# A change to a kernel

A Trainium2 kernel in raw Bass. Each change is traced through the code before it is run; then its result is given, and at the end why.

## The inputs

From the reference program:

~~~python
kernel_name = 'mk_decoder_postln_d1_seqx_r4_7557f7'
~~~

The reference program's inputs, by name, type and shape:

~~~text
x: float32 [16, 128, 1024]
ctx_4096: float32 [16, 128, 1024]
L0_attn_w_q: float32 [1024, 1024]
L0_attn_w_k: float32 [1024, 1024]
L0_attn_w_v: float32 [1024, 1024]
L0_attn_w_out: float32 [1024, 1024]
L0_xattn_weight: float32 [128, 128, 3]
L0_ffn_w_gate: float32 [2752, 1024]
L0_ffn_w_up: float32 [2752, 1024]
L0_ffn_w_down: float32 [1024, 2752]
~~~

## The kernel

This version passes the check below. Parts that the changes do not touch are left out, as marked.

~~~python
from contextlib import ExitStack
import numpy as np
import concourse.bass as bass
from concourse import mybir
P = 128
B, S, D = 16, 128, 1024
H, HD = 16, 64
KT = D // P
I = 2752
IT = -(-I // P)
HALF = 512
WCH = 16
CW = D * I // WCH // P
# ... lines 14 to 17 left out
FIT = 2.0 ** 14
FOLD = 2.0 ** -21
# ... lines 20 to 28 left out
U8 = mybir.dt.uint8
AX_X = mybir.AxisListType.X
# ... lines 31 to 36 stand in the diff
    eng.nop(nofuse=True)
class Steps:
    def __init__(self, eng, sem):
        self.eng, self.sem, self.start, self.turn, self.n = eng, sem, 0, 0, 0
    def done(self, ins):
        ins.then_inc(self.sem, 1)
        self.n += 1
        return self.n
    def wait(self, n):
        self.eng.wait_ge(self.sem, self.start + self.turn + n)
# ... lines 47 to 55 left out
def decoder(nc, x, xT_in, ctx, wqT, wkT, wvT, woT, w_ffn, conv_w, cos, sin, causal, ident, out):
    x1_dram = nc.dram_tensor("x1_scratch", (B, S, D), F32, kind="Internal").ap()
    sim_dram = nc.dram_tensor("sim_scratch", (B, 3, PITCH), F32, kind="Internal").ap()
    tern_dram = nc.dram_tensor("ternary_scratch", (3 * WCH, P, CW), U8, kind="Internal").ap()
    with ExitStack() as stack:
        def sb(name, shape, dt):
            return stack.enter_context(nc.sbuf_tensor(name, shape, dt))
        def sem(name):
            return stack.enter_context(nc.semaphore(name))
        ps = stack.enter_context(nc.psum_tensor("ps", [P, 8, HALF], F32))
        idf = sb("idf", [P, P], F32)
        idb = sb("idb", [P, P], BF16)
        expo = sb("expo", [P, 2, 9], F32)
        wsc = sb("wsc", [P, 3], F32)
        magic = sb("magic", [P, 1], F32)
        weights = sb("weights", [P, 4 * KT + 2, D], F32)
        w_parts = weights[:, 0:4 * KT].rearrange("p j n -> p (j n)").bitcast(F16) \
# ... lines 73 to 99 left out
        wsq = sb("wsq", [P, 4, KT], F32)
        wnorm = sb("wnorm", [P, 4, 4], F32)
        wboth = sb("wboth", [P, 2], F32)
        cosb = sb("cosb", [P, HD], F32)
        sinb = sb("sinb", [P, 2, HD // 2], F32)
# ... lines 105 to 111 stand in the diff
        q = sb("q", [P, D], F32)
        k = sb("k", [P, D], F32)
        v = sb("v", [P, D], F32)
# ... lines 115 to 118 left out
        prob = sb("prob", [P, 2, 4, P], F32)
# ... lines 120 to 124 left out
        sq = sb("sq", [P, 9, P], F32)
# ... lines 126 to 132 left out
        tern = sb("tern", [P, 2, CW], FP8)
# ... lines 134 to 150 left out
        rstd2 = sb("rstd2", [P, 2], F32)
        const_in = sem("const_in")
# ... lines 153 to 159 stand in the diff
        x_max = sem("x_max")
        x_max_all = sem("x_max_all")
        x_scale = sem("x_scale")
        parts_high = sem("parts_high")
        parts_ready = sem("parts_ready")
        set_up = sem("set_up")
        x_loaded = sem("x_loaded")
# ... lines 167 to 177 left out
        pj_full = [sem("pj_full0"), sem("pj_full1")]
        pj_free = [sem("pj_free0"), sem("pj_free1")]
        roped = sem("roped")
# ... lines 181 to 184 left out
        prob_ready = sem("prob_ready")
        pv_full = sem("pv_full")
# ... lines 187 to 196 left out
        dve_steps, pool_steps = sem("dve_steps"), sem("pool_steps")
# ... lines 198 to 230 left out
            return b * 4 + j
        def pj_uses(n, j):
# ... lines 233 to 239 stand in the diff
                if between is not None and mode == "cut":
                    between()
                body(lo, mode, True, True)
                with eng.Fori(lo + 1, hi) as b:
                    if steps is not None:
                        steps.loop(b - (lo + 1), per[mode])
                    body(b, mode, True, True)
                if steps is not None:
                    steps.end_loop(hi - (lo + 1), mode)
# ... lines 249 to 251 left out
        @block.sync
        def _(sp):
# ... lines 254 to 269 stand in the diff
                    for row in range(3):
                        lo, hi = (-(-max(P * r - kk, 0) // 3) for r in (row, row + 1))
                        for at, to in ((lo, lo + 32), (lo + 32, hi)):
                            sp.dma_start(sims[kk][at:to], sim_dram[bass.ds(n, 1), row, 0:D].broadcast_to([to - at, D])) \
                                .then_inc(sims_loaded[kk], 16)
            def load_x1(n):
                sp.dma_start(x1p[:, 1:D + 1], x1_dram[bass.ds(n, 1)].rearrange("o s d -> s (o d)")).then_inc(x1_loaded, 16)
            def turn(b, mode, has_next, has_next2):
# ... lines 278 to 291 left out
                if has_next2:
                    sp.wait_ge(parts_ready, b + 2)
                    sp.dma_start(x_in[:], xT_in[bass.ds(b + 2, 1)].rearrange("o p n -> p (o n)")).then_inc(x_loaded, 16)
                sp.wait_ge(ctx_squared, b)
                sp.wait_ge(ctx_mult, b)
                row = ctx[bass.ds(b, 1)].rearrange("o (p j) c -> p (o j) c", j=8)
                sp.dma_start(ctx9[:, 0:8], row).then_inc(ctx_loaded, 16)
                sp.dma_start(ctx9[0:P - 1, 8:9], row[1:P, 0:1]).then_inc(ctx_loaded, 16)
                def residual_load():
                    sp.dma_start(xres, x[bass.ds(b, 1)].rearrange("o s d -> s (o d)")).then_inc(xres_loaded, 16)
                first = isinstance(b, int) and b == 0
                if not first:
                    sp.wait_ge(x1_stored, b * 16)
                    residual_load()
                if not has_next:
                    for m, w8m in enumerate((gate8, up8)):
                        src = tern_dram[m * WCH:(m + 1) * WCH].rearrange("r p n -> (r p n)").rearrange("(k p n) -> p k n", p=P, n=I)
                        for t in (0, 4):
                            sp.dma_start(w8m[:, t:t + 4].bitcast(U8), src[:, t:t + 4]).then_inc(ffn_in, 16)
                    src = tern_dram[2 * WCH:3 * WCH].rearrange("r p n -> (r p n)").rearrange("(i n) -> i n", n=D)
                    full = (IT - 1) * P
                    src_t = src[0:full].rearrange("(k p) n -> p k n", p=P)
                    for lo, hi in ((0, 7), (7, 14), (14, IT - 1)):
                        sp.dma_start(down8[:, lo:hi].bitcast(U8), src_t[:, lo:hi]).then_inc(ffn_in, 16)
                    sp.dma_start(down8[0:I - full, IT - 1].bitcast(U8), src[full:I]).then_inc(ffn_in, 16)
                if has_next and not has_next2:
                    for w in range(2):
                        sp.wait_ge(pj_full[w], pj_uses(B - 1, 5) + 1)
                        sp.wait_ge(tern_stored[w], 16 * 3 * WCH // 2)
                    load_x1(0)
                    sp.wait_ge(roped, 4 * B)
                    sp.dma_start(convw, conv_w).then_inc(convw_in, 16)
                    sp.wait_ge(parts_ready, B)
                    load_sims(0)
                if mode != "plain":
                    for c in range(2, SUMS if mode == "sum" else CUTS):
                        if mode == "cut":
                            w_store(c - 2)
                        w_load(c)
                    if mode == "cut":
                        w_store(CUTS - 2)
                        w_store(CUTS - 1)
                if first:
                    sp.wait_ge(w_split, 4 * KT)
                    residual_load()
                if not has_next:
                    sp.wait_ge(weighed, 3)
                    load_sims(1)
                    sp.wait_ge(pair_free[0], 1)
                    load_x1(1)
                sp.wait_ge(sims_ready, b + 1)
                for j, row in ((0, 1), (1, 2), (1, 0)):
                    off = 1 if row == 0 else 0
                    dst = sim_dram[bass.ds(b, 1), row, off:off + D].rearrange("o (p t) -> p (o t)", t=8)
                    sp.dma_start(dst, cosines[:, j]).then_inc(sims_stored, 16)
# ... lines 347 to 366 left out
        def _(pe):
# ... lines 368 to 373 left out
            def product(bank, partsT, weights, half):
                for t in range(KT):
                    for a, w in ((0, 0), (0, 1), (1, 0)):
                        ins = nc.tensor.matmul(ps[:, bank], partsT[:, a, t], weights[:, t, w, half * HALF:(half + 1) * HALF],
                                               start=(t == 0 and a + w == 0), stop=(t == KT - 1 and a == 1))
                return ins
            def qkv(n, j):
                m, half = ((0, 0), (1, 0), (0, 1), (1, 1), (2, 0), (2, 1))[j]
# ... lines 382 to 385 left out
            def conv(n, uses):
                if not (isinstance(uses, int) and uses == 0):
                    pe.wait_ge(pair_free[0], uses)
                for kk in range(3):
                    pe.wait_ge(conv_ready, n * 3 + (kk + 1))
                    for a, w in ((0, 0), (0, 1), (1, 0)):
                        for c in range(2):
                            ins = nc.tensor.matmul(ps[:, c], convw_parts[:, w, kk], conv_parts[:, kk, a, c * HALF:(c + 1) * HALF],
                                                   start=(kk == 0 and a + w == 0), stop=(kk == 2 and a == 1))
                ins.then_inc(pair_full[0], 1)
            def xq_T(n, uses):
                pe.wait_ge(xq_ready, n + 1)
                if not (isinstance(uses, int) and uses == 0):
                    pe.wait_ge(pair_free[1], uses)
                bank = ps[:, 2].bitcast(BF16)
# ... lines 401 to 419 stand in the diff
                        qkv(b + 1, j)
                def qk_T(u):
                    pe.wait_ge(roped, 4 if isinstance(b, int) and b == 0 else b * 4 + (2 * u + 2))
                    transposes(tr_pair(b, u), [s[:, (4 * u + t) * P:(4 * u + t + 1) * P] for s in (q, k) for t in range(4)])
                def scores(u):
# ... lines 425 to 427 left out
                    for t in range(4):
                        for r in range(2):
                            ins = nc.tensor.matmul(ps[:, SC + r, t * P:(t + 1) * P], qkT[64 * r:64 * r + 64, 0, t],
# ... lines 431 to 435 left out
                def pv(u):
# ... lines 437 to 441 left out
                    for t in range(4):
                        for r in range(2):
                            h = 8 * u + 2 * t + r
                            ins = nc.tensor.matmul(ps[64 * r:64 * r + 64, OB + u, t * P:(t + 1) * P], v[:, h * HD:(h + 1) * HD],
# ... lines 446 to 456 left out
                if not has_next:
                    pe.wait_ge(convw_ready, 1)
                    for c in range(2):
# ... lines 460 to 467 stand in the diff
                if isinstance(b, int) and b == 0:
                    pe.wait_ge(w_split, KT * 4)
                if not has_next:
                    pe.wait_ge(pair_free[0], 1)
                for c in range(2):
                    pe.wait_ge(pj_free[c], pj_out(b))
# ... lines 474 to 482 stand in the diff
                for c, (at, n) in enumerate(CHUNKS):
                    w = c % 2
                    pe.wait_ge(pair_free[w], i * 4 + (1 + c // 2))
                    apart(pe)
                    for a, w8m in enumerate((gate8, up8)):
                        for t in range(KT):
                            ins = nc.tensor.matmul(ps[:, 2 * w + a, 0:n], xqT[:, t], w8m[:, t, at:at + n],
                                                   start=(t == 0), stop=(t == KT - 1))
                    ins.then_inc(pair_full[w], 1)
# ... lines 492 to 495 left out
                for u, (lo, hi) in enumerate(HT_USES):
# ... lines 497 to 501 left out
                    for t in range(lo, hi):
                        ins = nc.tensor.transpose(bank[:, (t - lo) * P:(t - lo + 1) * P], hq[:, t * P:(t + 1) * P], idb[:])
# ... lines 504 to 506 left out
                for t in range(IT):
# ... lines 508 to 513 left out
                    for c in range(2):
                        ins = nc.tensor.matmul(ps[:, AC + c], hT[:, t], down8[:, t, c * HALF:(c + 1) * HALF],
                                               start=(t == 0), stop=(t == IT - 1))
                ins.then_inc(acc_full, 1)
            for c in range(2):
                pe.wait_ge(pj_free[c], pj_out(B - 1) + 1)
# ... lines 520 to 525 left out
        def _(act):
            def copy_bank(w, pair, dst):
                act.wait_ge(tr_full[w], pair + 1)
# ... lines 529 to 541 stand in the diff
                    .then_inc(x_rounded, 1)
# ... lines 543 to 548 stand in the diff
            def conv_high_part(n, kk):
                act.wait_ge(weighed, n * 3 + (kk + 1))
                if not (isinstance(n, int) and n == 0 and kk == 0):
# ... lines 552 to 560 stand in the diff
                        nc.scalar.activation(wch[:, c % 2], wch[:, c % 2], ACT.Abs,
                                             accum_out=abs_part[:, bass.ds(b * SUMS + c, 1)]).then_inc(wch_free[c % 2], 1)
                def exps(u):
                    for r in range(2):
                        act.wait_ge(max_ready, b * 4 + (2 * u + r + 1))
                        for t in range(4):
                            h = 8 * u + 2 * t + r
                            ins = nc.scalar.activation(prob[:, r, t], prob[:, r, t], ACT.Exp, scale=undo[:, 0, 0:1],
                                                       bias=negmax[:, r, t:t + 1], accum_out=rowsum[:, h:h + 1])
                        ins.then_inc(exp_ready, 1)
                def oT_high_part(u):
                    if u == 0:
                        act.wait_ge(pj_full[1], b * 4 + 3)
                    act.wait_ge(pv_full, b * 2 + (u + 1))
                    if u == 0 and isinstance(b, int) and b == 0:
                        act.wait_ge(w_split, 4 * KT)
                    nc.scalar.copy(oT[:, 0, 4 * u:4 * u + 4], ps[:, OB + u].rearrange("p (t n) -> p t n", n=P)) \
                        .then_inc(oT_high, 1)
# ... lines 579 to 584 stand in the diff
                for w in range(2):
# ... lines 586 to 588 left out
                    conv_high_part(0, 1)
# ... lines 590 to 605 stand in the diff
                abs_chunk(3)
# ... lines 607 to 615 stand in the diff
                    v_chunk(b + 1, 0)
                if has_next2:
                    high_x(b + 2)
                if has_next:
                    v_chunk(b + 1, 1)
                abs_chunk(6)
                abs_chunk(7)
            def square(n):
                m, t = n // KT, n % KT
# ... lines 625 to 646 stand in the diff
                    w = c % 2
                    act.wait_ge(pair_full[w], i * 4 + (2 + c // 2))
                    nc.scalar.activation(silu[:, w, 0:n], ps[:, 2 * w, 0:n], ACT.Silu, scale=xscale[:, 1:2]) \
# ... lines 650 to 663 left out
        def _(dve):
            st = Steps(dve, dve_steps)
            def rope(n, j):
                dve.wait_ge(pj_full[j % 2], pj_uses(n, j) + 1)
                dve.wait_ge(roped, n * 4 + j)
                src = ps[:, PJ + j % 2]
                nc.vector.scalar_tensor_tensor(out=rope_c[:].rearrange("p (h d) -> p h d", d=HD),
                                               in0=src.rearrange("p (h d) -> p h d", d=HD), scalar=FOLD,
                                               in1=cosb[:].unsqueeze(1).broadcast_to([P, 8, HD]), op0=ALU.mult, op1=ALU.mult)
                src = src.rearrange("p (h i e) -> p e h i", i=HD // 2, e=2)
                dst = rope_s[:].rearrange("p (h i e) -> p e h i", i=HD // 2, e=2)
                for e in range(2):
                    ins = nc.vector.scalar_tensor_tensor(out=dst[:, e], in0=src[:, 1 - e], scalar=FOLD,
                                                         in1=sinb[:, e].unsqueeze(1).broadcast_to([P, 8, HD // 2]),
                                                         op0=ALU.mult, op1=ALU.mult)
                ins.then_inc(pj_free[j % 2], 1)
# ... lines 680 to 689 stand in the diff
                st.wait(s)
                s = st.done(power(xfit[:, 2:3], xfit[:, 1:2]))
                st.wait(s)
                s = st.done(nc.vector.reciprocal(xfit[:, 3:4], xfit[:, 2:3]))
                st.wait(s)
                nc.vector.tensor_scalar(xfit[:, 4:5], xfit[:, 3:4], FIT, None, ALU.mult).then_inc(x_scale, 1)
                s = st.done(nc.vector.tensor_scalar(xfit[:, 5:6], xfit[:, 2:3], 1.0 / FIT / FOLD, None, ALU.mult))
                st.wait(s)
            def x_undo(slot):
                st.done(nc.vector.scalar_tensor_tensor(out=undo[:, slot, 0:1], in0=xfit[:, 5:6], scalar=xfit[:, 5:6],
                                                       in1=wboth[:, 0:1], op0=ALU.mult, op1=ALU.mult))
                s = st.done(nc.vector.tensor_scalar(undo[:, slot, 1:2], xfit[:, 5:6], wboth[:, 1:2], None, ALU.mult))
                st.wait(s)
# ... lines 703 to 710 stand in the diff
                nc.vector.reduce_sum(abs_sum[:, 0:3], abs_part[:].rearrange("p (m c) -> p m c", m=3), AX_X).then_inc(abs_done, 1)
                dve.wait_ge(abs_summed, 1)
                s = st.done(nc.vector.tensor_scalar(wsc[:], abs_all[:, 0:3], 1.0 / (D * I), EPS_Q, ALU.mult, ALU.max))
                st.wait(s)
                for a, half in enumerate((0.5, -0.5)):
# ... lines 716 to 718 left out
            def scale_steps(src, scale):
                st.wait(st.done(nc.vector.tensor_reduce(amax[:, 0:1], src, AX_X, ALU.max, apply_absolute_value=True)))
                st.wait(st.done(nc.vector.tensor_scalar(amax[:, 1:2], amax[:, 0:1], EPS_Q, 1.0 / 127.0, ALU.max, ALU.mult)))
# ... lines 722 to 764 left out
            def scale_x(norms):
                st.wait(st.done(norm_out(x2n, norms)))
                scale_steps(x2n, xscale[:, 0:1])
                nc.vector.tensor_scalar(xscale[:, 1:3], wsc[:, 0:2], amax[:, 1:2], None, ALU.mult).then_inc(xs_ready, 1)
            def integers_x(n):
                dve.wait_ge(x_rounded, n + 1)
                nc.vector.tensor_scalar(xq, xrnd, MAGIC, 127.0, ALU.subtract, ALU.min).then_inc(xq_ready, 1)
            def xqT_out(uses):
                dve.wait_ge(pair_full[1], uses + 1)
                nc.vector.tensor_scalar(xqT, ps[:, 2].bitcast(BF16).rearrange("p (t n) -> p t n", n=P), -128.0, None,
                                        ALU.max).then_inc(pair_free[1], 1)
            def split_w(m, tiles):
                for t in tiles:
                    n = KT * m + t
# ... lines 779 to 794 stand in the diff
                        dve.wait_ge(wch_free[(c + 1) % 2], wch_uses(b, mode, c + 1))
# ... lines 796 to 817 left out
                def normalise(u):
                    for r in range(2):
                        dve.wait_ge(exp_ready, b * 4 + (2 * u + r + 1))
                        sums = slice(8 * u + r, 8 * u + 8, 2)
                        st.wait(st.done(nc.vector.reciprocal(rinv[:, sums], rowsum[:, sums])))
                        nc.vector.tensor_tensor(prob[:, r], prob[:, r], rinv[:, sums].unsqueeze(2).broadcast_to([P, 4, P]),
                                                ALU.mult).then_inc(prob_ready, 1)
                def oT_low_part(u):
                    dve.wait_ge(oT_high, b * 2 + (u + 1))
                    nc.vector.tensor_tensor(oT[:, 1, 4 * u:4 * u + 4], ps[:, OB + u].rearrange("p (t n) -> p t n", n=P),
                                            oT[:, 0, 4 * u:4 * u + 4], ALU.subtract).then_inc(oT_ready, 1)
                last = not has_next
                if has_next:
                    rope(b + 1, 0)
# ... lines 832 to 859 stand in the diff
                    norm_sums(x2n)
# ... lines 861 to 868 stand in the diff
                    scale_x(1)
                dve.wait_ge(ctx_mult, b + 1)
                nc.vector.reduce_sum(dot[:], sq[:, 0:8], AX_X).then_inc(dots_ready, 1)
                if last:
# ... lines 873 to 878 stand in the diff
                cut_chunk(4)
                if has_next2:
                    x_undo(2)
                    low_x(b + 2)
                dve.wait_ge(xres_loaded, b * 16 + 16)
                for c in range(2):
                    if c == 1 and not has_next:
                        xqT_out(0)
                    dve.wait_ge(pj_full[c], pj_out(b) + 1)
                    half = xres[:, c * HALF:(c + 1) * HALF]
# ... lines 889 to 900 left out
                if has_next:
                    st.wait(st.done(nc.vector.tensor_copy(undo[:, 0], undo[:, 1])))
                if has_next2:
                    s = st.done(nc.vector.tensor_copy(undo[:, 1], undo[:, 2]))
# ... lines 905 to 908 left out
                nc.vector.tensor_scalar(rstd[:, 0:1], mv[:, 1:2], EPS_LN, None, ALU.add).then_inc(var_ready, 1)
# ... lines 910 to 925 stand in the diff
            nc.vector.memset(ctx9[96:128, 8:9], 0.0)
            dve.wait_ge(const_in, 64)
# ... lines 928 to 969 stand in the diff
                    at, n = CHUNKS[c]
                    dve.wait_ge(pair_free[c % 2], i * 4 + (2 + c // 2))
                    return st.done(nc.vector.tensor_reduce(hmax[:, c:c + 1], hbuf[:, at:at + n], AX_X, ALU.max,
                                                           apply_absolute_value=True))
                for c, (at, n) in enumerate(CHUNKS):
                    w = c % 2
                    dve.wait_ge(silu_ready, i * len(CHUNKS) + (c + 1))
                    nc.vector.scalar_tensor_tensor(out=hbuf[:, at:at + n], in0=ps[:, 2 * w + 1, 0:n], scalar=xscale[:, 2:3],
                                                   in1=silu[:, w, 0:n], op0=ALU.mult, op1=ALU.mult).then_inc(pair_free[w], 1)
# ... lines 979 to 1024 left out
        def _(pool):
            st = Steps(pool, pool_steps)
            def rope_add(n, j):
                pool.wait_ge(pj_free[j % 2], pj_uses(n, j) + 1)
                if isinstance(n, int) and n == 0:
                    dst = (q, k)[j // 2][:, j % 2 * HALF:(j % 2 + 1) * HALF]
                else:
                    dst = (q, k)[j % 2][:, j // 2 * HALF:(j // 2 + 1) * HALF]
                    pool.wait_ge(tr_full[j % 2], tr_pair(n - 1, j // 2) + 1)
                nc.gpsimd.tensor_tensor(dst, rope_c[:], rope_s[:], ALU.add).then_inc(roped, 1)
            def x_all(n):
                pool.wait_ge(x_max, n + 1)
                if not (isinstance(n, int) and n == 0):
# ... lines 1038 to 1049 stand in the diff
            def copy_x2(n):
                pool.wait_ge(xs_ready, n + 1)
                apart(pool)
                nc.gpsimd.tensor_copy(x2c[:], x2n).then_inc(x2_copied, 1)
            def turn(b, mode, has_next, has_next2):
# ... lines 1055 to 1059 left out
                nc.gpsimd.tensor_tensor(sq[:, 0:8], ctx9[:, 0:8], ctx9[:, 1:9], ALU.mult).then_inc(ctx_mult, 1)
                if not has_next:
# ... lines 1062 to 1067 stand in the diff
                    rope_add(b + 1, 3)
                pool.wait_ge(dots_ready, b + 1)
# ... lines 1070 to 1082 left out
                if has_next and not has_next2:
                    pool.wait_ge(sims_ready, b + 1)
                    for w in range(2):
                        pool.wait_ge(pj_full[w], pj_uses(B - 1, 5) + 1)
                    st.wait(st.done(nc.gpsimd.memset(down8[64:P, IT - 1], 0.0)))
                    nc.gpsimd.memset(x1p[:, 0:1], 0.0).then_inc(set_up2, 1)
                    nc.gpsimd.memset(x1p[:, D + 1:D + 2], 0.0).then_inc(set_up2, 1)
                    pool.wait_ge(set_up2, 2)
                    pool.wait_ge(conv_max, 1)
                    nc.gpsimd.partition_all_reduce(cfit[:, 1:2], cfit[:, 0:1], P, RMAX).then_inc(conv_max_all, 1)
                pool.wait_ge(var_ready, b + 1)
                nc.gpsimd.tensor_tensor(rstd[:, 1:2], rstd[:, 0:1], expo[:, 0, 0:1], ALU.pow).then_inc(rstd_ready, 1)
# ... lines 1095 to 1111 stand in the diff
            copy_x2(0)
            with pool.Fori(0, B - 1) as i:
# ... lines 1114 to 1147 left out
~~~

## The check

Each version is built for the chip and then run in the instruction-level simulator with its race detector on. The run must end, and the outputs must be finite and agree with the reference within bounds. A version can fail by a data race, a semaphore race, a deadlock, NaN or inf, wrong values, a read of memory that it has not written, or a refusal by the build. The simulator fills memory that was never written with NaN and refuses most reads of bytes that still belong to an earlier tile.

## Change 1, to the kernel above

~~~diff
--- before.py
+++ after.py
@@ -31,6 +31,7 @@
 RADD = bass.bass_isa.ReduceOp.add
 RMAX = bass.bass_isa.ReduceOp.max
 CHUNKS = [(c * HALF, min(HALF, I - c * HALF)) for c in range(-(-I // HALF))]
+SPLITS_ACT = [n for n in range(4 * KT) if n % 4 and not 2 * KT <= n < 3 * KT]
 HT_USES = ((0, 6), (6, 12), (12, 17), (17, 22))
 HQ_NEEDS = [-(-min(hi * P, I) * 4 // I) for _, hi in HT_USES]
 def apart(eng):
@@ -105,7 +106,8 @@
         maskb = sb("maskb", [P, P], F32)
         x_in = sb("x_in", [P, D], F32)
         xT = sb("xT", [P, 2, KT, P], F16)
-        xfit = sb("xfit", [P, 8], F32)
+        xfit = sb("xfit", [P, 9], F32)
+        scale0 = sb("scale0", [P, 3], F32)
         undo = sb("undo", [P, 3, 2], F32)
         rope_c = sb("rope_c", [P, HALF], F32)
         rope_s = sb("rope_s", [P, HALF], F32)
@@ -153,7 +155,10 @@
         w_in = [[sem(f"w{m}_in{h}") for h in range(KT // 2)] for m in "qkvo"]
         w_squared = sem("w_squared")
         w_norm = sem("w_norm")
+        w_norm_sum = sem("w_norm_sum")
         w_norm_all = sem("w_norm_all")
+        raw_used = sem("raw_used")
+        x0_loaded = sem("x0_loaded")
         w_scale = sem("w_scale")
         w_high = sem("w_high")
         w_split = sem("w_split")
@@ -233,7 +238,15 @@
             return j // 2 if isinstance(n, int) and n == 0 else n * 4 + (j // 2 - 1)
         def pj_out(b):
             return 4 * B - 1 if isinstance(b, int) and b == B - 1 else b * 4 + 6
+        def raw_wait(eng, n):
+            m, t = (n - 2) // KT, (n - 2) % KT
+            if n >= 2 and m < 3:
+                if t == KT - 1:
+                    eng.wait_ge(pj_full[1], m + 1)
+                else:
+                    eng.wait_ge(raw_used, (KT - 1) * m + t + 1)
         PJ, TR, SC, OB = 0, 2, 4, 6
+        NORM = 7
         TH, AC = 4, 6
         def turns(eng, body, steps=None, between=None, per=None):
             for mode, lo, hi in (("sum", 0, PASS), ("cut", PASS, B - 2)):
@@ -254,16 +267,15 @@
             for dst, src in ((idf[:], ident), (cosb[:], cos), (sinb[:], sin.rearrange("p (e i) -> p e i", e=2)),
                              (maskb[:], causal)):
                 sp.dma_start(dst, src).then_inc(const_in, 16)
-            sp.dma_start(x_in[:], xT_in[0]).then_inc(x_loaded, 16)
+            sp.dma_start(v[:], xT_in[0]).then_inc(x0_loaded, 16)
             for m, w in enumerate((wqT, wkT, wvT, woT)):
                 for h in range(KT // 2):
                     n = KT * m + 2 * h
                     sp.dma_start(weights[:, n + 2:n + 4], w.rearrange("(k p) n -> p k n", p=P)[:, 2 * h:2 * h + 2]) \
                         .then_inc(w_in[m][h], 16)
-                if m == 1:
-                    sp.wait_ge(parts_ready, 1)
+                if m == 0:
                     sp.dma_start(x_in[:], xT_in[1]).then_inc(x_loaded, 16)
-            sp.wait_ge(set_up, 3)
+            sp.wait_ge(set_up, 4)
             sp.dma_start(sim_dram[:, 0, 0:1], zrow[0:B], allow_slow_non_contiguous=True).then_inc(sims_stored, 16)
             def load_sims(n):
                 for kk in range(3):
@@ -401,19 +413,29 @@
                 for t in range(KT):
                     ins = nc.tensor.transpose(bank[:, t * P:(t + 1) * P], xq[:, t * P:(t + 1) * P], idb[:])
                 ins.then_inc(pair_full[1], 1)
+            ones = prob[:, 0, 0]
+            def w_total(m):
+                pe.wait_ge(w_squared, KT * (m + 1))
+                nc.tensor.matmul(ps[:, NORM, KT * m:KT * (m + 1)], ones, wsq[:, m], start=True, stop=True) \
+                    .then_inc(w_norm, 1)
             def first_qkv(m):
-                pe.wait_ge(parts_ready, 1)
-                for half in range(2):
-                    if m:
-                        pe.wait_ge(pj_free[half], m)
+                at = (PJ, TR, PJ)[m]
+                if m == 2:
+                    for half in range(2):
+                        pe.wait_ge(pj_free[half], 1)
                 for t in range(KT):
-                    pe.wait_ge(w_split, KT * m + t + 1)
+                    if t % 2 == 0:
+                        pe.wait_ge(w_in[m][t // 2], 16)
                     for half in range(2):
-                        for a, w in ((0, 0), (0, 1), (1, 0)):
-                            ins = nc.tensor.matmul(ps[:, PJ + half], xT[:, a, t], w_parts[:, m, t, w, half * HALF:(half + 1) * HALF],
-                                                   start=(t == 0 and a + w == 0), stop=(t == KT - 1 and a == 1))
+                        ins = nc.tensor.matmul(ps[:, at + half], v[:, t * P:(t + 1) * P],
+                                               weights[:, KT * m + t + 2, half * HALF:(half + 1) * HALF],
+                                               start=(t == 0), stop=(t == KT - 1))
                         if t == KT - 1:
                             ins.then_inc(pj_full[half], 1)
+                    if t < KT - 1:
+                        ins.then_inc(raw_used, 1)
+                    if t == (KT - 1, KT - 2, KT - 3)[m]:
+                        w_total(m)
             def turn(b, mode, has_next, has_next2):
                 def proj(j):
                     if has_next:
@@ -460,8 +482,12 @@
                         pe.wait_ge(pj_free[c], pj_out(b))
                     conv(0, 0)
                 proj(3)
+                if isinstance(b, int) and b == 0:
+                    w_total(3)
                 prob_T(1)
                 proj(4)
+                if isinstance(b, int) and b == 0:
+                    pe.wait_ge(w_scale, 4)
                 pv(1)
                 proj(5)
                 pe.wait_ge(oT_ready, b * 2 + 2)
@@ -474,9 +500,11 @@
                     product(PJ + c, oT, w_parts[:, 3], c).then_inc(pj_full[c], 1)
                     if c == 0 and not has_next:
                         xq_T(0, 0)
-            pe.wait_ge(const_in, 64)
+            pe.wait_ge(set_up, 1)
+            pe.wait_ge(x0_loaded, 16)
             for m in range(3):
                 first_qkv(m)
+            pe.wait_ge(const_in, 64)
             turns(pe, turn)
             def turn2(i, has_next):
                 pe.wait_ge(pair_free[1], i * 4 + 1)
@@ -529,13 +557,19 @@
                 nc.scalar.copy(dst, ps[:, TR + w].rearrange("p (t n) -> p t n", t=4)).then_inc(tr_free[w], 1)
             def high_x(n):
                 act.wait_ge(x_scale, n + 1)
-                if not (isinstance(n, int) and n == 0):
-                    act.wait_ge(pj_full[1], 3 if isinstance(n, int) and n == 1 else pj_uses(n - 1, 5) + 1)
-                nc.scalar.mul(xT[:, 0].rearrange("p t n -> p (t n)"), x_in[:], xfit[:, 4:5]).then_inc(parts_high, 1)
+                first = isinstance(n, int) and n == 1
+                if not first:
+                    act.wait_ge(pj_full[1], pj_uses(n - 1, 5) + 1)
+                nc.scalar.mul(xT[:, 0].rearrange("p t n -> p (t n)"), x_in[:], xfit[:, 4:5]) \
+                    .then_inc(parts_high, 2 if first else 1)
             def v_chunk(n, c):
                 act.wait_ge(pj_full[c], pj_uses(n, 4 + c) + 1)
-                act.wait_ge(pv_full, n * 2)
-                nc.scalar.mul(v[:, c * HALF:(c + 1) * HALF], ps[:, PJ + c], FOLD).then_inc(pj_free[c], 1)
+                if isinstance(n, int) and n == 0:
+                    act.wait_ge(w_scale, 3)
+                    nc.scalar.mul(v[:, c * HALF:(c + 1) * HALF], ps[:, PJ + c], scale0[:, 2:3]).then_inc(pj_free[c], 1)
+                else:
+                    act.wait_ge(pv_full, n * 2)
+                    nc.scalar.mul(v[:, c * HALF:(c + 1) * HALF], ps[:, PJ + c], FOLD).then_inc(pj_free[c], 1)
             def round_x(n):
                 act.wait_ge(xs_ready, n + 1)
                 nc.scalar.activation(xrnd, x2n, ACT.Identity, scale=xscale[:, 0:1], bias=magic[:, 0:1]) \
@@ -543,6 +577,7 @@
             def high_w(n):
                 m, t = n // KT, n % KT
                 act.wait_ge(w_scale, m + 1)
+                raw_wait(act, n)
                 if n >= 2:
                     act.wait_ge(w_split, n - 1)
                 nc.scalar.mul(w_parts[:, m, t, 0], weights[:, n + 2], wnorm[:, m, 2:3]).then_inc(w_high, 1)
@@ -552,9 +587,15 @@
                     act.wait_ge(conv_ready, n * 3 + kk)
                 nc.scalar.copy(conv_parts[:, kk, 0], convG[:, kk + 1]).then_inc(conv_high, 1)
             def turn(b, mode, has_next, has_next2):
-                def high_wo(t):
-                    if isinstance(b, int) and b == 0:
-                        high_w(3 * KT + t)
+                first = isinstance(b, int) and b == 0
+                def square_wo(lo, hi):
+                    if first:
+                        for t in range(lo, hi):
+                            square(3 * KT + t)
+                def high_wo(lo, hi):
+                    if first:
+                        for t in range(lo, hi):
+                            high_w(3 * KT + t)
                 def abs_chunk(c):
                     if mode == "sum":
                         act.wait_ge(wch_loaded[c % 2], b * (16 * SUMS // 2) + 16 * (c // 2 + 1))
@@ -579,6 +620,7 @@
                 last = not has_next
                 for w in range(2):
                     copy_bank(w, tr_pair(b, 0), qkT[:, w])
+                square_wo(0, 2)
                 if last:
                     conv_high_part(0, 0)
                 act.wait_ge(scores_full, b * 2 + 1)
@@ -590,16 +632,18 @@
                 act.wait_ge(ctx_loaded, b * 32 + 32)
                 act.wait_ge(dots_ready, b)
                 nc.scalar.square(sq[:], ctx9[:]).then_inc(ctx_squared, 1)
-                high_wo(5)
-                abs_chunk(0)
+                square_wo(2, 5)
+                if not first:
+                    abs_chunk(0)
                 act.wait_ge(pv_full, b * 2)
                 for w in range(2):
                     copy_bank(w, tr_pair(b, 2), probT[:, w])
                 if last:
                     conv_high_part(0, 2)
                 exps(1)
-                high_wo(6)
-                high_wo(7)
+                square_wo(5, KT)
+                if first:
+                    abs_chunk(0)
                 abs_chunk(1)
                 oT_high_part(0)
                 abs_chunk(2)
@@ -607,9 +651,15 @@
                 act.wait_ge(pv_full, b * 2 + 1)
                 for w in range(2):
                     copy_bank(w, tr_pair(b, 3), probT[:, w])
-                abs_chunk(4)
-                abs_chunk(5)
+                high_wo(1, 4)
+                if not first:
+                    abs_chunk(4)
+                    abs_chunk(5)
                 oT_high_part(1)
+                high_wo(5, KT)
+                if first:
+                    abs_chunk(4)
+                    abs_chunk(5)
                 if last:
                     round_x(0)
                 if has_next:
@@ -625,22 +675,18 @@
                 act.wait_ge(w_in[m][t // 2], 16)
                 if n:
                     act.wait_ge(w_squared, n)
-                nc.scalar.activation(sq[:, 0:8].rearrange("p a n -> p (a n)"), weights[:, n + 2], ACT.Square,
+                nc.scalar.activation(tern[:].rearrange("p a n -> p (a n)").bitcast(BF16)[:, 0:D], weights[:, n + 2], ACT.Square,
                                      accum_out=wsq[:, m, t:t + 1]).then_inc(w_squared, 1)
-            high_x(0)
             for n in range(KT):
                 square(n)
-            for n in range(KT, KT + 2):
-                square(n)
-            for n in range(4 * KT):
-                if n % 4 and n < 3 * KT + 4:
+                if n == 1:
+                    high_x(1)
+            for n in range(2 * KT):
+                square(n + KT)
+                if n in SPLITS_ACT:
                     high_w(n)
-                if n + KT + 2 < 4 * KT:
-                    square(n + KT + 2)
-                if n == 3 * KT + 1:
-                    high_x(1)
-                    v_chunk(0, 0)
-                    v_chunk(0, 1)
+            v_chunk(0, 0)
+            v_chunk(0, 1)
             turns(act, turn)
             def turn2(i, has_next):
                 for c, (at, n) in enumerate(CHUNKS):
@@ -680,10 +726,14 @@
             def power(dst, src):
                 return nc.vector.tensor_scalar(dst.bitcast(U32), src.bitcast(U32), 0x7F800000, None, ALU.bitwise_and)
             def x_maximum(n):
-                dve.wait_ge(x_loaded, n * 16 + 16)
-                if not (isinstance(n, int) and n == 0):
+                first = isinstance(n, int) and n == 0
+                if first:
+                    dve.wait_ge(x0_loaded, 16)
+                else:
+                    dve.wait_ge(x_loaded, n * 16)
                     dve.wait_ge(x_max_all, n)
-                nc.vector.tensor_reduce(xfit[:, 0:1], x_in[:], AX_X, ALU.max, apply_absolute_value=True).then_inc(x_max, 1)
+                nc.vector.tensor_reduce(xfit[:, 0:1], v[:] if first else x_in[:], AX_X, ALU.max,
+                                        apply_absolute_value=True).then_inc(x_max, 1)
             def x_factors(n):
                 dve.wait_ge(x_max_all, n + 1)
                 s = st.done(nc.vector.tensor_scalar(xfit[:, 1:2], xfit[:, 6:7], 1e-30, None, ALU.max))
@@ -703,8 +753,8 @@
             def low_x(n):
                 dve.wait_ge(parts_high, n + 1)
                 high, low = (xT[:, a].rearrange("p t n -> p (t n)") for a in range(2))
-                nc.vector.scalar_tensor_tensor(out=low, in0=x_in[:], scalar=xfit[:, 4:5], in1=high,
-                                               op0=ALU.mult, op1=ALU.subtract).then_inc(parts_ready, 1)
+                nc.vector.scalar_tensor_tensor(out=low, in0=x_in[:], scalar=xfit[:, 4:5], in1=high, op0=ALU.mult,
+                                               op1=ALU.subtract).then_inc(parts_ready, 2 if isinstance(n, int) and n == 1 else 1)
             def thresholds():
                 for w in range(2):
                     dve.wait_ge(wch_free[w], 3 * WCH // 2)
@@ -779,16 +829,18 @@
                     high, low = w_parts[:, m, t, 0], w_parts[:, m, t, 1]
                     if n >= 2:
                         dve.wait_ge(w_split, n - 1)
-                    if t % 4:
-                        dve.wait_ge(w_high, n - n // 4)
+                    if n in SPLITS_ACT:
+                        dve.wait_ge(w_high, SPLITS_ACT.index(n) + 1)
                     else:
+                        raw_wait(dve, n)
                         st.wait(st.done(nc.vector.tensor_scalar(high, weights[:, n + 2], wnorm[:, m, 2:3], None, ALU.mult)))
                     nc.vector.scalar_tensor_tensor(out=low, in0=weights[:, n + 2], scalar=wnorm[:, m, 2:3], in1=high,
                                                    op0=ALU.mult, op1=ALU.subtract).then_inc(w_split, 1)
             def turn(b, mode, has_next, has_next2):
-                def split_wo(t):
-                    if isinstance(b, int) and b == 0:
-                        split_w(3, range(t, t + 1))
+                first = isinstance(b, int) and b == 0
+                def split_more(m, lo, hi):
+                    if first:
+                        split_w(m, range(lo, hi))
                 def cut_chunk(c):
                     if mode == "cut":
                         u = b - PASS
@@ -832,28 +884,24 @@
                 mask_max(0)
                 if last:
                     conv_low_part(0, 0)
-                split_wo(2)
+                split_more(2, 6, 7)
                 normalise(0)
                 if has_next:
                     rope(b + 1, 1)
                 else:
                     conv_low_part(0, 1)
                     convw_factors()
-                split_wo(3)
+                split_more(2, 7, 8)
                 mask_max(1)
                 if last:
                     conv_low_part(0, 2)
                 dve.wait_ge(ctx_squared, b + 1)
                 dve.wait_ge(sims_ready, b)
                 nc.vector.reduce_sum(nsq[:], sq[:], AX_X).then_inc(norms_ready, 1)
-                split_wo(4)
-                split_wo(5)
                 cut_chunk(0)
                 normalise(1)
                 if has_next:
                     rope(b + 1, 2)
-                split_wo(6)
-                split_wo(7)
                 oT_low_part(0)
                 if last:
                     residual(0, 0)
@@ -861,8 +909,14 @@
                 cut_chunk(1)
                 if has_next:
                     rope(b + 1, 3)
+                if first:
+                    w_factors(3)
+                    st.wait(st.done(nc.vector.tensor_tensor(wboth[:, 1:2], wnorm[:, 2, 3:4], wnorm[:, 3, 3:4], ALU.mult)))
+                    x_undo(1)
+                    st.wait(st.done(nc.vector.tensor_tensor(undo[:, 0, 1:2], xfit[:, 7:8], wboth[:, 1:2], ALU.mult)))
                 if has_next2:
                     x_maximum(b + 2)
+                split_more(3, 0, 4)
                 cut_chunk(2)
                 if last:
                     oT_low_part(1)
@@ -873,6 +927,7 @@
                     integers_x(0)
                 else:
                     oT_low_part(1)
+                split_more(3, 4, KT)
                 if has_next2:
                     x_factors(b + 2)
                 cut_chunk(3)
@@ -910,16 +965,35 @@
                 dve.wait_ge(rstd_ready, b + 1)
                 nc.vector.tensor_scalar(xres, xres, mv[:, 0:1], rstd[:, 1:2], ALU.subtract, ALU.mult) \
                     .then_inc(x1_ready, 1)
-            def w_sum(m):
-                dve.wait_ge(w_squared, KT * (m + 1))
-                nc.vector.reduce_sum(wnorm[:, m, 0:1], wsq[:, m], AX_X).then_inc(w_norm, 1)
             def w_factors(m):
+                dve.wait_ge(w_norm, m + 1)
+                st.wait(st.done(nc.vector.reduce_sum(wnorm[:, m, 0:1], ps[:, NORM, KT * m:KT * (m + 1)], AX_X)))
+                nc.vector.tensor_scalar(wnorm[:, m, 0:1], wnorm[:, m, 0:1], 1e-36, None, ALU.max).then_inc(w_norm_sum, 1)
                 dve.wait_ge(w_norm_all, m + 1)
                 st.wait(st.done(power(wnorm[:, m, 1:2], wnorm[:, m, 1:2])))
-                st.wait(st.done(nc.vector.reciprocal(wnorm[:, m, 2:3], wnorm[:, m, 1:2])))
-                st.done(nc.vector.tensor_scalar(wnorm[:, m, 3:4], wnorm[:, m, 1:2], 1.0 / FIT, None, ALU.mult))
-                nc.vector.tensor_scalar(wnorm[:, m, 2:3], wnorm[:, m, 2:3], FIT, None, ALU.mult).then_inc(w_scale, 1)
+                ins = nc.vector.tensor_scalar(wnorm[:, m, 2:3], wnorm[:, m, 1:2], 2.0 * FIT, None, ALU.mult)
+                if m < 3:
+                    st.wait(st.done(ins))
+                    ins = nc.vector.tensor_tensor(scale0[:, m:m + 1], wnorm[:, m, 2:3], xfit[:, 8:9], ALU.mult)
+                ins.then_inc(w_scale, 1)
                 dve.wait_ge(w_scale, m + 1)
+                st.wait(st.done(nc.vector.reciprocal(wnorm[:, m, 3:4], wnorm[:, m, 2:3])))
+            def first_rope(j):
+                m, half = j // 2, j % 2
+                dve.wait_ge(pj_full[half], m + 1)
+                dve.wait_ge(roped, j)
+                src = ps[:, (PJ, TR)[m] + half]
+                nc.vector.scalar_tensor_tensor(out=rope_c[:].rearrange("p (h d) -> p h d", d=HD),
+                                               in0=src.rearrange("p (h d) -> p h d", d=HD), scalar=scale0[:, m:m + 1],
+                                               in1=cosb[:].unsqueeze(1).broadcast_to([P, 8, HD]), op0=ALU.mult, op1=ALU.mult)
+                src = src.rearrange("p (h i e) -> p e h i", i=HD // 2, e=2)
+                dst = rope_s[:].rearrange("p (h i e) -> p e h i", i=HD // 2, e=2)
+                for e in range(2):
+                    ins = nc.vector.scalar_tensor_tensor(out=dst[:, e], in0=src[:, 1 - e], scalar=scale0[:, m:m + 1],
+                                                         in1=sinb[:, e].unsqueeze(1).broadcast_to([P, 8, HD // 2]),
+                                                         op0=ALU.mult, op1=ALU.mult)
+                ins.then_inc(pj_free[half], 1)
+            nc.vector.memset(prob[:, 0, 0], 1.0).then_inc(set_up, 1)
             nc.vector.memset(expo[:], -0.5).then_inc(set_up, 1)
             nc.vector.memset(zrow[:], 0.0).then_inc(set_up, 1)
             nc.vector.memset(magic[:], MAGIC)
@@ -928,42 +1002,26 @@
             nc.vector.tensor_copy(idb[:], idf[:]).then_inc(set_up, 1)
             x_maximum(0)
             x_factors(0)
-            low_x(0)
-            st.wait(st.done(nc.vector.tensor_copy(xfit[:, 7:8], xfit[:, 5:6])))
-            w_sum(0)
+            st.done(nc.vector.tensor_copy(xfit[:, 7:8], xfit[:, 5:6]))
+            st.wait(st.done(nc.vector.reciprocal(xfit[:, 8:9], xfit[:, 5:6])))
+            x_maximum(1)
+            x_factors(1)
+            low_x(1)
             w_factors(0)
-            split_w(0, range(KT - 1))
-            x_maximum(1)
-            w_sum(1)
-            split_w(0, range(KT - 1, KT))
+            first_rope(0)
+            first_rope(1)
+            split_w(0, range(KT))
             w_factors(1)
-            split_w(1, range(1))
-            rope(0, 0)
-            split_w(1, range(1, 2))
-            rope(0, 1)
-            split_w(1, range(2, KT - 1))
-            x_factors(1)
-            w_sum(2)
-            split_w(1, range(KT - 1, KT))
+            first_rope(2)
+            split_w(1, range(2))
+            first_rope(3)
+            split_w(1, range(2, KT))
+            st.wait(st.done(nc.vector.scalar_tensor_tensor(out=wboth[:, 0:1], in0=wnorm[:, 0, 3:4], scalar=HD ** -0.5,
+                                                           in1=wnorm[:, 1, 3:4], op0=ALU.mult, op1=ALU.mult)))
+            st.wait(st.done(nc.vector.scalar_tensor_tensor(out=undo[:, 0, 0:1], in0=xfit[:, 7:8], scalar=xfit[:, 7:8],
+                                                           in1=wboth[:, 0:1], op0=ALU.mult, op1=ALU.mult)))
             w_factors(2)
-            split_w(2, range(1))
-            rope(0, 2)
-            split_w(2, range(1, 2))
-            rope(0, 3)
-            split_w(2, range(2, KT - 1))
-            w_sum(3)
-            split_w(2, range(KT - 1, KT))
-            w_factors(3)
-            split_w(3, range(1))
-            low_x(1)
-            split_w(3, range(1, 2))
-            st.done(nc.vector.scalar_tensor_tensor(out=wboth[:, 0:1], in0=wnorm[:, 0, 3:4], scalar=HD ** -0.5,
-                                                   in1=wnorm[:, 1, 3:4], op0=ALU.mult, op1=ALU.mult))
-            st.wait(st.done(nc.vector.tensor_tensor(wboth[:, 1:2], wnorm[:, 2, 3:4], wnorm[:, 3, 3:4], ALU.mult)))
-            x_undo(1)
-            st.done(nc.vector.scalar_tensor_tensor(out=undo[:, 0, 0:1], in0=xfit[:, 7:8], scalar=xfit[:, 7:8],
-                                                   in1=wboth[:, 0:1], op0=ALU.mult, op1=ALU.mult))
-            st.wait(st.done(nc.vector.tensor_tensor(undo[:, 0, 1:2], xfit[:, 7:8], wboth[:, 1:2], ALU.mult)))
+            split_w(2, range(6))
             turns(dve, turn, st, thresholds, DVE_TURN)
             def turn2(i, has_next):
                 def h_max(c):
@@ -1038,12 +1096,9 @@
                     pool.wait_ge(x_scale, n)
                 apart(pool)
                 nc.gpsimd.partition_all_reduce(xfit[:, 6:7], xfit[:, 0:1], P, RMAX).then_inc(x_max_all, 1)
-            def w_all(m):
-                pool.wait_ge(w_norm, m + 1)
-                st.wait(st.done(nc.gpsimd.partition_all_reduce(wnorm[:, m, 1:2], wnorm[:, m, 0:1], P, RADD)))
-                st.wait(st.done(nc.gpsimd.tensor_scalar(wnorm[:, m, 1:2], wnorm[:, m, 1:2], 1e-36, None, ALU.max)))
-                st.wait(st.done(nc.gpsimd.tensor_tensor(wnorm[:, m, 2:3], wnorm[:, m, 1:2], expo[:, 0, 0:1], ALU.pow)))
-                nc.gpsimd.tensor_tensor(wnorm[:, m, 1:2], wnorm[:, m, 1:2], wnorm[:, m, 2:3], ALU.mult).then_inc(w_norm_all, 1)
+            def w_root(m):
+                pool.wait_ge(w_norm_sum, m + 1)
+                nc.gpsimd.tensor_tensor(wnorm[:, m, 1:2], wnorm[:, m, 0:1], expo[:, 0, 0:1], ALU.pow).then_inc(w_norm_all, 1)
             def rstd_out(n):
                 pool.wait_ge(var2_ready, n)
                 nc.gpsimd.tensor_tensor(rstd2[:, 1:2], rstd2[:, 0:1], expo[:, 0, 0:1], ALU.pow).then_inc(rstd2_ready, 1)
@@ -1062,6 +1117,8 @@
                     rstd_out(1)
                 if has_next:
                     rope_add(b + 1, 2)
+                if isinstance(b, int) and b == 0:
+                    w_root(3)
                 if has_next2:
                     x_all(b + 2)
                 if has_next:
@@ -1095,17 +1152,16 @@
             def abs_total():
                 pool.wait_ge(abs_done, 1)
                 nc.gpsimd.partition_all_reduce(abs_all[:, 0:3], abs_sum[:, 0:3], P, RADD).then_inc(abs_summed, 1)
-            pool.wait_ge(set_up, 3)
             x_all(0)
-            w_all(0)
             x_all(1)
-            w_all(1)
+            pool.wait_ge(set_up, 4)
+            w_root(0)
             rope_add(0, 0)
             rope_add(0, 1)
-            w_all(2)
+            w_root(1)
             rope_add(0, 2)
             rope_add(0, 3)
-            w_all(3)
+            w_root(2)
             turns(pool, turn, st, abs_total, POOL_TURN)
             pool.wait_ge(pj_full[1], pj_out(B - 1) + 1)
             nc.gpsimd.memset(hq[:, I:IT * P], 0.0).then_inc(padded, 1)
~~~

### Trace

1. Hunks in order.
- `SPLITS_ACT` is a new list: n%4≠0 and outside 16..23, so 1..3, 5..7, 9..11, 13..15, 25..27, 29..31.
- `xfit` grows to 9 columns; `scale0` [P,3] is added.
- New semaphores: `w_norm_sum`, `raw_used`, `x0_loaded`.
- New `raw_wait`; `NORM = 7` names PSUM bank 7.
- sync loads the x of batch 0 into `v` and the x of batch 1 into `x_in` earlier; `set_up` reaches 4.
- PE gains `ones = prob[:, 0, 0]`, `w_total`, and a raw fp32 `first_qkv` on banks 0/1 and 2/3. In turn 0 it gains `w_total(3)` after `proj(3)`, and a `w_scale` 4 wait before `pv(1)`.
- ACT: `high_x`, `v_chunk` and `high_w` change; `square_wo` and `high_wo` are spread through turn 0; `square` writes junk into `tern`.
- DVE: `x_maximum`, `low_x`, `split_w`, `w_factors` and `first_rope` change. `w_factors(3)` and the splits 22..31 move into turn 0.
- Pool: `w_all` becomes `w_root`; `w_root(3)` moves into turn 0.

2. Junk output. CW = 1024*2752/16/128 = 1376, so `tern` holds 2752 bytes per partition, or 1376 bf16. The slice `[:, 0:D]` needs 1024 and fits. Turn 0 has mode "sum", and the printed cut work is under `mode == "cut"`. No overflow.

3. Counts for x. `x_in` holds batch 1 at `x_loaded` 16, and `x_maximum(1)` waits 16. Batch 2 brings 32, and `x_maximum(2)` waits 32. `high_x(1)` adds 2 to `parts_high`, and `low_x(1)` waits 2 and adds 2 to `parts_ready`. The turn 0 load waits `parts_ready, b + 2` = 2. The numbers agree.

4. Does `v` get overwritten while PE still reads x0? `v_chunk(0,0)` waits `pj_full[0]` ≥ 3 and writes columns 0..511. The only matmul left then reads `v[:, 896:1024]`. `v_chunk(0,1)` waits `pj_full[1]` ≥ 3, after that matmul. DVE's read of `v` in `x_maximum(0)` precedes `w_scale` 3, which `v_chunk` waits for. Ordered.

5. Raw weights. High part n lands in slot n, where raw n-2 lives. For n=2, `raw_wait` asks `raw_used` ≥ 1. For n=9 (raw 7) it asks `pj_full[1]` ≥ 1. For n=12 (raw 10, m=1, t=2) it asks 7+3 = 10. For n=25 (raw 23) it asks `pj_full[1]` ≥ 3. Each count follows the PE read it names, and squares of earlier rows are finished by `w_scale`.

6. Start-up progress. `w_total(0)` needs `w_squared` 8. ACT does squares 0 and 1, then `high_x(1)`, which needs `x_scale` 2 from DVE and Pool, both free of weights. `w_total(1)` needs 16, reached by square 15 before `high_w(7)`. `w_total(2)` at t=5 needs 24, reached by square 23 before `high_w(15)`. ACT's previous `high_w(14)` needs `w_split` 13, and DVE's split 12 needs raw 10, long used. DVE then does `split_w(2, range(6))`; its last, n=21, needs raw 19, `raw_used` 18, issued before `w_total(2)`. Start-up ends with `w_split` = 22.

7. Removed PE waits on `w_split` in `first_qkv`. Do turn 0 projections read unsplit q/k parts? The waits inside `qkv` are left out. `v_chunk(0,*)` waits `w_scale` 3, which DVE posts after all of `split_w(1)`, and it frees the banks that later projections use. For `proj(4)`, bank 0 is freed by `rope(1, 2)`, after `split_more(2, 7, 8)`. So the order would hold through `pj_free`, if the unseen lines wait on it as its counts suggest.

8. Bank 7. `pv(1)` writes OB+1 = 7. DVE reads `ps[:, NORM, 24:32]` in `w_factors(3)` before `w_scale` 4, and PE waits for 4 before `pv(1)`. That reuse is guarded.

9. Is `ones` still ones at `w_total(3)`? The memset writes `prob[:, 0, 0]` once. In turn 0 the `exps(0)` line `nc.scalar.activation(prob[:, r, t], prob[:, r, t], ACT.Exp` rewrites it, and `normalise` multiplies it. `w_total(3)` comes after `proj(3)`, so its stationary operand is attention data. Its guard is `w_squared` ≥ 32, posted after `exps(1)` on ACT. `normalise(1)` waits only `exp_ready` 3 before writing `prob[:, 0]`. Nothing printed orders that write with the PE read: a race, and a wrong norm of wo in any case.

10. Turn 0 on ACT, in the new order: `exps(1)`, `square_wo(5, KT)`, `abs_chunk(0)`, `abs_chunk(1)`, `oT_high_part(0)`, `abs_chunk(2)`, `abs_chunk(3)`, the copies, `high_wo(1, 4)`, `oT_high_part(1)`, `high_wo(5, KT)`. The old code had `high_wo(6)` and `high_wo(7)` before `oT_high_part(0)`. The body of `oT_high_part` lies between hunks, at lines 571 to 578, and is unchanged: `if u == 0 and isinstance(b, int) and b == 0:` then `act.wait_ge(w_split, 4 * KT)`. With b = 0 passed as an int from `body(lo, ...)`, ACT stops for `w_split` ≥ 32.

11. Who brings `w_split` to 32? DVE in turn 0: `split_more(2, 6, 7)` gives 23 and `split_more(2, 7, 8)` gives 24. Then come `mask_max(1)`, `normalise(1)`, `rope(1, 2)` and `oT_low_part(0)`, and only later `w_factors(3)` and `split_more(3, 0, 4)`. `oT_low_part(0)` has `dve.wait_ge(oT_high, b * 2 + (u + 1))` = 1, posted only by ACT's copy behind the `w_split` 32 wait. So DVE waits for ACT with `w_split` at 24, and ACT waits for 32.

12. Could another engine break the cycle? `w_split` is incremented only in `split_w` on DVE. `oT_high` 1 comes only from that copy. Even with DVE past it, n=25 is in `SPLITS_ACT` and needs `w_high` 13 from `high_w(25)`, which stands on ACT after the stalled instruction. Two independent cycles, with no timing involved.

13. Remaining places. Pool's `w_root(3)` waits `w_norm_sum` 4, never posted, and PE blocks at `w_scale` 4; both are consequences. `scale0` and `xfit[:, 8:9]` are written before use. `tensor_tensor` pow on Pool uses SBUF operands only.

14. Ranking. The ACT/DVE cycle in turn 0 is certain on every schedule, so the run cannot end. The `prob` race of step 9 is reachable before the stall and may be what the detector names instead; it is the main rival. The forecast is a hang in turn 0 with `w_split` stuck at 24.

Verdict before the run: it deadlocks (chance of passing: 2 in 100).

### Result

The version failed with a data race.

~~~text
RaceCondition: Single-core race (core 0)
READ(prob) without proper synchronization with prior op WRITE(prob) which is DVE instruction #114, but this READ is only synchronized with DVE instructions through #111.
Prior Instruction I-4047 : DVE TensorTensor wait:S[dve_steps]>=43 out=[dt.float32@prob_set:[[1024, 128], [1, 512]]] in=[dt.float32@prob_set:[[1024, 128], [1, 512]], dt.float32@rinv_set+8:[[16, 128], [2, 4], [0, 128]]] op=AluOpType.mult  update:S[prob_ready]++1
Current Instruction I-820 :  PE Matmult wait:S[w_squared]>=32 out=[dt.float32@ps_set+3608:[[4096, 128], [1, 8]]] in=[dt.float32@wsq_set+24:[[32, 128], [1, 8]], dt.float32@prob_set:[[1024, 128], [1, 128]]] start_tensor_calc=True stop_tensor_calc=True tile_size=(128, 128) tile_position=(0, 0)  update:S[w_norm]++1
~~~

## Trying a fix

Step 9 found this: the PE Matmult I-820, waiting `w_squared` 32, takes `prob` as `ones` while DVE's `normalise` TensorTensor I-4047 (#114, signalling `prob_ready`) writes it; PE is synchronised only through #111. A repair needs ones nobody rewrites before `w_total(3)`, and must cure the cycle of steps 10 to 12.

~~~diff
--- before.py
+++ after.py
@@ -134,4 +134,5 @@
         below = sb("below", [P, CW], FP8)
         tern = sb("tern", [P, 2, CW], FP8)
+        w_ones = tern[:].rearrange("p a n -> p (a n)").bitcast(F32)[:, D // 2:D // 2 + P]
         abs_part = sb("abs_part", [P, 3 * WCH], F32)
         abs_sum = sb("abs_sum", [P, 4], F32)
@@ -414,5 +415,5 @@
                     ins = nc.tensor.transpose(bank[:, t * P:(t + 1) * P], xq[:, t * P:(t + 1) * P], idb[:])
                 ins.then_inc(pair_full[1], 1)
-            ones = prob[:, 0, 0]
+            ones = w_ones
             def w_total(m):
                 pe.wait_ge(w_squared, KT * (m + 1))
@@ -646,5 +647,6 @@
                     abs_chunk(0)
                 abs_chunk(1)
-                oT_high_part(0)
+                if not first:
+                    oT_high_part(0)
                 abs_chunk(2)
                 abs_chunk(3)
@@ -656,6 +658,8 @@
                     abs_chunk(4)
                     abs_chunk(5)
+                high_wo(5, KT)
+                if first:
+                    oT_high_part(0)
                 oT_high_part(1)
-                high_wo(5, KT)
                 if first:
                     abs_chunk(4)
@@ -903,5 +907,6 @@
                 if has_next:
                     rope(b + 1, 2)
-                oT_low_part(0)
+                if not first:
+                    oT_low_part(0)
                 if last:
                     residual(0, 0)
@@ -926,7 +931,10 @@
                 if last:
                     integers_x(0)
-                else:
+                elif not first:
                     oT_low_part(1)
                 split_more(3, 4, KT)
+                if first:
+                    oT_low_part(0)
+                    oT_low_part(1)
                 if has_next2:
                     x_factors(b + 2)
@@ -994,5 +1002,5 @@
                                                          op0=ALU.mult, op1=ALU.mult)
                 ins.then_inc(pj_free[half], 1)
-            nc.vector.memset(prob[:, 0, 0], 1.0).then_inc(set_up, 1)
+            nc.vector.memset(w_ones, 1.0).then_inc(set_up, 1)
             nc.vector.memset(expo[:], -0.5).then_inc(set_up, 1)
             nc.vector.memset(zrow[:], 0.0).then_inc(set_up, 1)
~~~

The junk squares fill bytes 0 to 2047 of `tern`; the ones take 2048 to 2559 of 2752, and DVE's `w_norm` 4 wait precedes its cut work. In turn 0 both oT parts now follow all splits, so `w_split` reaches 32 without `oT_high`. The risks are an unseen early use of `tern` and left-out waits in `pv` or `qkv`; they look smaller than the chance of success. Chance of passing: 70 in 100.

The patched version passed the check.

The pass confirms that the race is gone and that turn 0 ends; the patched version was not run on a chip. It cures both faults: `w_ones` keeps its value through `w_total(3)`, and the `w_split` 32 wait now stands behind the wo splits. In turn 0 `oT_high_part(0)` and `oT_low_part(0)` again follow all the wo splits, as they did before the change. That bytes 2048 to 2559 of `tern` were idle rested partly on left-out lines.

## Why change 1 failed

A read must be synchronised with a prior write of the same bytes; the rule is the race detector's. Before the change no PE instruction read ones: Pool's `partition_all_reduce` summed the norms, all four of them before the turns. The second rule is that a wait can end only if its increments do not stand behind what the waiter does later; the old order kept it, with `high_wo(7)` ahead of `oT_high_part(0)`.

A chip would be harmed (not run). `exps(0)` has already rewritten `prob[:, 0, 0]`, so even a wait would leave a norm that differs per partition. `wo` is scaled by the contraction row's norm and undone by the output row's, so they no longer cancel. The Trainium skill's overview also calls unsynced concurrent access a real hazard.

The trace in hindsight. Step 9 had the exact pair and guard. Step 14 misranked it: the race "is reachable before the stall and may be what the detector names instead". It treated a missing order as a matter of timing. The detector judges the waits, so with no ordering line the race is as certain as the cycle.

Most of what shows which comes first was in the printed code; some of PE's lines before `proj(3)` are left out. ACT runs `square_wo(5, KT)`, which brings `w_squared` to 32, before `oT_high_part(0)`, where it would stall. PE's `w_total(3)` stands after `proj(3)`, whose bank is freed by `rope(1, 1)`, ahead of DVE's stop at `oT_low_part(0)`.

The cycle of steps 10 to 12 recounts correctly, but no run showed it alone: the race ended the first run, and the patched version moves both halves of the cycle behind the splits. The counts in steps 5, 6 and 12 hold. Step 1 says that the splits 22..31 move into turn 0; `split_wo` already did 26..31 there, so only 22..25 move, which decides nothing.

To carry over. When a constant is parked in a working buffer and one of its readers moves into the main loop, list every write to that buffer before the moved read. If an unordered access and a later stall both exist, trace whether each engine reaches the access before the stall, and rank the race first if so.
